# A change to a kernel

A Trainium2 kernel in raw Bass. Each change is traced through the code before it is run; then its result is given, and at the end why.

## The inputs

From the reference program:

~~~python
kernel_name = 'mk_flamingo_gated_d2_seqx_r8_8f299c'
~~~

The reference program's inputs, by name, type and shape:

~~~text
x: float32 [8, 128, 256]
ctx_2048: float32 [8, 128, 256]
g_xattn: float32 [2]
g_ffn: float32 [2]
L0_xattn_gamma: float32 []
L0_ffn_gate_w: float32 [256, 768]
L0_ffn_up_w: float32 [256, 768]
L0_ffn_down_w: float32 [768, 256]
L0_ffn_gate_scale: float32 [768]
L0_ffn_up_scale: float32 [768]
L0_ffn_down_scale: float32 [256]
L1_xattn_Wq: float32 [256, 256]
L1_xattn_bq: float32 [256]
L1_xattn_Wkv: float32 [256, 512]
L1_xattn_bkv: float32 [512]
L1_xattn_Wp: float32 [256, 256]
L1_xattn_bp: float32 [256]
L1_ffn_Wr: float32 [256, 12]
L1_ffn_br: float32 [12]
L1_ffn_w1: float32 [12, 256, 640]
L1_ffn_b1: float32 [12, 640]
L1_ffn_w2: float32 [12, 640, 256]
L1_ffn_b2: float32 [12, 256]
L1_ffn_Wp1: float32 [256, 128]
L1_ffn_bp1: float32 [128]
L1_ffn_Wp2: float32 [128, 1]
L1_ffn_bp2: float32 [1]
~~~

## The kernel

This version passes the check below. Parts that the changes do not touch are left out, as marked.

~~~python
from contextlib import ExitStack
import concourse.bass as bass
from concourse import mybir
F32 = mybir.dt.float32
F16 = mybir.dt.float16
BF16 = mybir.dt.bfloat16
F8 = mybir.dt.float8e4
I32 = mybir.dt.int32
U32 = mybir.dt.uint32
ALU = mybir.AluOpType
ACT = mybir.ActivationFunctionType
AX = mybir.AxisListType
P = 128
MAGIC = 12582912.0
UP = 256.0
UP2 = UP * UP
HUP = 64.0
OFF16 = 1024.0
EPS = 1e-5
# ... lines 20 to 22 left out
):
    NB, S, D = x.shape
    KC = D // P
    T = NB * S
    F = gate_w.shape[1]
    FT = F // P
    HA = 8
    NJ = HA // 2
    H = 16
    HD = D // H
    NPAIR = H // 2
# ... lines 34 to 41 left out
    with ExitStack() as stack:
        def sb(name, shape, dt=F32):
            return stack.enter_context(nc.sbuf_tensor(name, shape, dt))
# ... lines 45 to 53 left out
        def sem(name):
            return stack.enter_context(nc.semaphore(name))
        slot = [stack.enter_context(nc.psum_tensor(f"slot{i}", [P, 1024], F32)) for i in range(2)]
        tbank = [stack.enter_context(nc.psum_tensor(f"tbank{i}", [P, 512], F32)) for i in range(2)]
        obank = stack.enter_context(nc.psum_tensor("obank", [P, 512], F32))
        mbank = stack.enter_context(nc.psum_tensor("mbank", [P, 512], F32))
        scratch = sb("scratch", [P, 9600])
        stage = sb("stage", [P, 2 * KC * F + FT * D])
        xs = sb("xs", [P, NB, D])
# ... lines 63 to 70 left out
        dsb = sb("dsb", [P, D])
        bqb = sb("bqb", [P, D])
# ... lines 73 to 82 left out
        half_gs = sb("half_gs", [P, FT])
# ... lines 84 to 96 left out
        wg = wffn16[:, 0:KC * F].rearrange("p (k f) -> p k f", k=KC)
        wu = wffn16[:, KC * F:2 * KC * F].rearrange("p (k f) -> p k f", k=KC)
        wd = wffn16[:, 2 * KC * F:].rearrange("p (t d) -> p t d", t=FT)
        identf = sb("identf", [P, P])
        identh = sb("identh", [P, P], F16)
# ... lines 102 to 109 left out
        sel = sb("sel", [P, 2, P], BF16)
# ... lines 111 to 129 left out
        vout = sb("vout", [P, KC])
# ... lines 131 to 137 stand in the diff
        csb = sb("csb", [P, D])
        qh = sb("qh", [P, 2, D], F16)
        ql = sb("ql", [P, 2, D], F16)
        kh = sb("kh", [P, D], F16)
        kl = sb("kl", [P, D], F16)
        vT = sb("vT", [P, KC, 2, P])
        msb = sb("msb", [P, 2, P])
        mT = sb("mT", [P, 2 * P], BF16)
        pA = view(stage, 0, [P, NJ, 2, KC, D])
        rz = sb("rz", [P, D])
# ... lines 148 to 153 stand in the diff
        fl = sb("fl", [P, FT, P], F16)
        yb = sb("yb", [P, D])
        qf = sb("qf", [P, D])
        qam = sb("qam", [P, H])
        qsc = sb("qsc", [P, H])
# ... lines 159 to 161 left out
        qT = sb("qT", [P, NPAIR, P], BF16)
        nmx = sb("nmx", [P, H])
# ... lines 164 to 166 left out
        NE = 4
        ex_flat = sb("ex_flat", [P, NE * T])
        ex = view(ex_flat, 0, [P, NE, T])
        p16 = sb("p16", [P, NE, T], F16)
        pT = sb("pT", [P, 2, NB, P], BF16)
# ... lines 172 to 236 left out
        ffn_read = sem("ffn_read")
# ... lines 238 to 240 left out
        var_ready = [sem(f"var_ready{i}") for i in range(4)]
        rstd_ready = [sem(f"rstd_ready{i}") for i in range(4)]
        xn_ready = [sem(f"xn_ready{i}") for i in range(4)]
        turned = {k: sem(f"turned_{k}") for k in ("ffn", "q", "out", "moe")}
        high_ready = {k: sem(f"high_ready_{k}") for k in ("ffn", "q", "out", "moe")}
        low_ready = {k: sem(f"low_ready_{k}") for k in ("ffn", "q", "out", "moe")}
        ctx_copied = sem("ctx_copied")
        ctx_turned = sem("ctx_turned")
        vT_ready = sem("vT_ready")
        qk_split = sem("qk_split")
        smax_filled = sem("smax_filled")
        max_ready = sem("max_ready")
        max_turned = sem("max_turned")
        mT_ready = sem("mT_ready")
        sexp_filled = sem("sexp_filled")
        pA_ready = sem("pA_ready")
        uz_filled = sem("uz_filled")
        uz_read = sem("uz_read")
        ffn_filled = sem("ffn_filled")
        tanh_ready = sem("tanh_ready")
# ... lines 261 to 266 stand in the diff
        qT_ready = sem("qT_ready")
# ... lines 268 to 271 left out
        exp_ready = sem("exp_ready")
# ... lines 273 to 279 left out
        proj_read = sem("proj_read")
# ... lines 281 to 303 left out
        act_waited = sem("act_waited")
# ... lines 305 to 341 stand in the diff
            rest = [i for i in range(H) if i not in BY_DVE]
            return pT_by_act, len(rest) * b + rest.index(h) + 1
# ... lines 344 to 349 stand in the diff
        block = stack.enter_context(nc.Block())
        @block.sync
        def _(sp):
            sp.dma_start(cs[:, :, :], ctx.rearrange("b s d -> s b d")).then_inc(in_x, 16)
            sp.dma_start(xs[:, :, :], x.rearrange("b s d -> s b d")).then_inc(in_x, 16)
# ... lines 355 to 406 left out
        def _(pool):
# ... lines 408 to 419 left out
            def root(n, k):
                pool.wait_ge(var_ready[k], n + 1)
                nc.gpsimd.tensor_tensor(rstd[:, k:k + 1], ve[:, k:k + 1], neg_half[:, 0:1],
                                        ALU.pow).then_inc(rstd_ready[k], 1)
            def round_probs(b, h):
                pool.wait_ge(exp_ready, H * b + h + 1)
# ... lines 426 to 432 stand in the diff
                    pool.wait_ge(negmax_ready, H * b + s + 1)
                    nc.gpsimd.tensor_tensor(nb[:, s:s + 1], nmx[:, s:s + 1], qsc[:, s:s + 1],
                                            ALU.mult).then_inc(bias_ready, 1)
                    if s >= 1:
# ... lines 437 to 456 stand in the diff
                for par in range(2):
# ... lines 458 to 465 left out
                    nc.gpsimd.tensor_tensor(w2l[par][:, :, :], w2f[par][:, :, :], w2h[par][:, :, :],
                                            ALU.subtract).then_inc(w_split[par], 1)
        @block.tensor
        def _(pe):
            mm = nc.tensor.matmul
            def split_mm(dst, a, al, w, wl_, extra=()):
                n = len(a)
                last = None
                for k in range(n):
                    for lhs, rhs in ((a[k], w[k]), (a[k], wl_[k]), (al[k], w[k])):
                        first = k == 0 and lhs is a[0] and rhs is w[0]
                        last = mm(dst, lhs, rhs, start=first, stop=(k == n - 1 and lhs is al[k]))
                return last
# ... lines 479 to 530 left out
                last.then_inc(done, 1)
# ... lines 532 to 569 stand in the diff
                    for par in range(2):
# ... lines 571 to 577 stand in the diff
                                          stop=(par == 1 and t == 1))
                last.then_inc(uz_filled, 1)
# ... lines 580 to 596 stand in the diff
                pe.wait_ge(fuse_ready, n + 1)
                for i in range(FT):
                    for part in (fh, fl):
                        last = mm(mbank[:, 0:D], part[:, i, :], wd[:, i, :],
                                  start=(i == 0 and part is fh), stop=(i == FT - 1 and part is fl))
# ... lines 602 to 633 stand in the diff
                if h == 0 and not first:
# ... lines 635 to 639 left out
            def turn_out(n):
                pe.wait_ge(o_normed, n + 1)
                turn(on, turned["out"])
            def project(n):
# ... lines 644 to 710 stand in the diff
                values_c(L, h - 1, False)
# ... lines 712 to 715 left out
            pe.wait_ge(low_ready["moe"], NB)
# ... lines 717 to 777 left out
        def _(act):
# ... lines 779 to 794 left out
            fn(wffn8, wffn[:, :], ACT.Copy, saturate=False).then_inc(ffn_w8, 1)
# ... lines 796 to 801 left out
            for c in range(KC):
                act.wait_ge(v_turned, c + 1)
                fn(vint[:, :, c * P:(c + 1) * P], tb16[c], ACT.Copy).then_inc(kv_placed, 1)
# ... lines 805 to 811 stand in the diff
                src = mbank[:, 0:D].rearrange("p (t j a d) -> p t j a d", t=KC, j=NJ, a=2)
                for par in range(2):
                    dst = vT[:, :, par, :].rearrange("p t (j a d) -> p t j a d", j=NJ, a=2)
                    last = fn(dst[:, :, :, par, :], src[:, :, :, par, :], ACT.Copy)
                last.then_inc(vT_ready, 1)
# ... lines 817 to 836 stand in the diff
                    last = fn(oh[:, k, :], mbank[:, k * P:(k + 1) * P], ACT.Identity, scale=vout[:, k:k + 1])
                last.then_inc(high_ready["out"], 1)
            def high_moe(n):
                act.wait_ge(turned["moe"], n + 1)
                act.sem_inc(act_waited, 1)
                fn(th_all[:, :, bass.ts(n, P)], mbank[:, 0:D].rearrange("p (k t) -> p k t", k=KC), ACT.Copy,
                   scale=UP).then_inc(high_ready["moe"], 1)
            def move_probs(b, h):
# ... lines 845 to 897 stand in the diff
            high_moe(NB - 1)
            act.wait_ge(diff_ready, 1)
            fn(el[:, :, :], dl[:, :, :], ACT.Exp).then_inc(exps_ready, 1)
            act.wait_ge(diff_ready, 2)
            fn(ep[:, :, :], dp[:, :, :], ACT.Exp).then_inc(exps_ready, 1)
# ... lines 903 to 922 left out
        def _(dve):
# ... lines 924 to 1028 left out
            for c in range(KC):
                last = ts(vq[:, c, :], vf[:, c, :], MAGIC, None, ALU.subtract)
# ... lines 1031 to 1046 stand in the diff
                    last = stt(out=dst[:, k, :], in0=mbank[:, k * P:(k + 1) * P],
                               scalar=UP if scale is None else scale[:, k:k + 1], in1=high[:, k, :],
                               op0=ALU.mult, op1=ALU.subtract)
# ... lines 1050 to 1056 stand in the diff
                    ts(qh[:, par, :], xn[0][:, :], hmask[:, par:par + 1], None, ALU.mult)
                dve.drain()
                stt(out=kl[:, :], in0=csb[:, :], scalar=UP, in1=kh[:, :], op0=ALU.mult, op1=ALU.subtract)
                for par in range(2):
# ... lines 1061 to 1071 stand in the diff
                dve.drain()
                tt(uz[:, :], mbank[:, 0:D], rz[:, :], ALU.mult).then_inc(uz_read, 1)
# ... lines 1074 to 1107 stand in the diff
                ts(qsn[:, :], qam[:, :], 0.25 / 127.0, 1e-8, ALU.mult, ALU.max)
                dve.drain()
                nc.vector.reciprocal(qrs[:, :], qsn[:, :])
                dve.drain()
                tt(q3, q3, qrs[:, :].unsqueeze(2).to_broadcast([P, H, HD]), ALU.mult)
                dve.drain()
                ts(qf[:, :], qf[:, :], 0.25, MAGIC, ALU.mult, ALU.add)
                dve.drain()
# ... lines 1116 to 1130 stand in the diff
                tt(on[:, :].rearrange("p (h d) -> p h d", d=HD), obank[:, 0:D].rearrange("p (h d) -> p h d", d=HD),
                   rsm[:, :].unsqueeze(2).to_broadcast([P, H, HD]), ALU.mult).then_inc(o_normed, 1)
            def add_out(n):
                dve.wait_ge(proj_filled, n + 1)
                stt(out=yb[:, :], in0=mbank[:, 0:D], scalar=gate_c[:, :], in1=bpb[:, :], op0=ALU.mult,
                    op1=ALU.add).then_inc(proj_read, 1)
                dve.wait_ge(proj_read, n + 1)
                tt(xs[:, n, :], xs[:, n, :], yb[:, :], ALU.add)
                dve.drain()
            def low_moe(n):
                dve.wait_ge(high_ready["moe"], n + 1)
                tok = bass.ts(n, P)
                stt(out=tl_all[:, :, tok], in0=mbank[:, 0:D].rearrange("p (k t) -> p k t", k=KC), scalar=UP,
                    in1=th_all[:, :, tok], op0=ALU.mult, op1=ALU.subtract).then_inc(low_ready["moe"], 1)
            def take_scales(b):
                if not isinstance(b, int) or b > 0:
                    dve.wait_ge(exp_ready, H * b)
# ... lines 1148 to 1212 stand in the diff
            nc.vector.reciprocal(rsm[:, :], sm[:, :])
            dve.drain()
# ... lines 1215 to 1221 stand in the diff
                last = tt(lg[:, b, :], mbank[:, b * E:(b + 1) * E], brs[:, :], ALU.add)
# ... lines 1223 to 1232 left out
            tt(dl[:, :, E:E + TOPK], t8[:, :, 0:TOPK], top.to_broadcast([P, NB, TOPK]),
               ALU.subtract).then_inc(diff_ready, 1)
# ... lines 1235 to 1327 left out
def kernel(**inputs):
# ... lines 1329 to 1334 left out
    for name in _INS:
# ... lines 1336 to 1339 left out
        args.append(nc.dram_tensor(f"in_{name}_dram", a.shape, _mybir.dt.from_np(a.dtype), kind="ExternalInput").ap())
    for i, (shape, dtype) in enumerate(_OUTS):
        dt = _mybir.dt.from_np(_np.dtype(dtype))
        args.append(nc.dram_tensor(f"out_{i}_dram", shape, dt, kind="ExternalOutput").ap())
# ... lines 1344 to 1346 left out
~~~

## The check

Each version is built for the chip and then run in the instruction-level simulator with its race detector on. The run must end, and the outputs must be finite and agree with the reference within bounds. A version can fail by a data race, a semaphore race, a deadlock, NaN or inf, wrong values, a read of memory that it has not written, or a refusal by the build. The simulator fills memory that was never written with NaN and refuses most reads of bytes that still belong to an earlier tile.

## Change 1, to the kernel above

~~~diff
--- before.py
+++ after.py
@@ -131,7 +131,7 @@
         vq = view(scratch, 28672, [P, KC, T], BF16)
         vint = sb("vint", [P, NB, D], BF16)
         st6 = sb("st6", [P, 6])
-        mv = sb("mv", [P, 2])
+        mv = sb("mv", [P, 4, 2])
         ve = sb("ve", [P, 4])
         rstd = sb("rstd", [P, 4])
         xn = [sb(f"xn{k}", [P, D]) for k in range(4)]
@@ -148,6 +148,8 @@
         uz = sb("uz", [P, D])
         xh = sb("xh", [P, KC, P], F16)
         xl = sb("xl", [P, KC, P], F16)
+        xqh = sb("xqh", [P, KC, P], F16)
+        xql = sb("xql", [P, KC, P], F16)
         th = sb("th", [P, FT, P])
         fa = sb("fa", [P, FT, P])
         fh = sb("fh", [P, FT, P], F16)
@@ -261,6 +263,7 @@
         fuse_ready = sem("fuse_ready")
         down_filled = sem("down_filled")
         down_read = sem("down_read")
+        q_read = sem("q_read")
         q_filled = sem("q_filled")
         q_stacked = sem("q_stacked")
         q_turned = sem("q_turned")
@@ -305,37 +308,16 @@
         bias_placed = sem("bias_placed")
         Y_CREDIT = 2 * NB
         HF_BUFS = 4
-        EXTRA = {1: [("smax", 0), ("smax", 1)], 2: [("smax", 2), ("smax", 3)],
-                 3: [("sexp", 0), ("sexp", 1)], 4: [("sexp", 2), ("sexp", 3)],
-                 10: [("ffn", 0), ("ffn", 1)]}
-        def slot_order(last):
-            order = []
-            for st in range(H):
-                order.append(("att", st))
-                order += [] if last else EXTRA.get(st, [])
-            return order
-        ORDER = {False: slot_order(False), True: slot_order(True)}
-        FRONT_ORDER = [u for st in sorted(EXTRA) for u in EXTRA[st]]
-        BY_DVE = (3, 7, 11, 15)
-        def slot_of(use, where):
-            return where.index(use) % 2
-        def slot_free(eng, use, b, where, first):
-            i = where.index(use)
-            if i >= 2:
-                kind, k = where[i - 2]
-            elif first or where is FRONT_ORDER:
-                return
-            else:
-                kind, k = "att", H - 2 + i - H
-            if kind == "att":
-                eng.wait_ge(exp_ready, H * b + k + 1)
-            n = b + 1 if where is not FRONT_ORDER else b
-            if kind == "smax":
-                eng.wait_ge(max_ready, NJ * n + k + 1)
-            if kind == "sexp":
-                eng.wait_ge(pA_ready, NJ * n + k + 1)
-            if kind == "ffn":
-                eng.wait_ge(ffn_read, 2 * n + k + 1)
+        BY_DVE = (7, 15)
+        NU = 2 * NJ
+        FU = FT // 2
+        UNITS = {0: [("ffn", 0)], 1: [("ffn", 1)], 2: [("ffn", 2)],
+                 3: [("smax", 0), ("smax", 1)], 4: [("smax", 2), ("smax", 3)],
+                 5: [("smax", 4), ("smax", 5)], 6: [("smax", 6), ("smax", 7)],
+                 8: [("sexp", 0), ("sexp", 1)], 9: [("sexp", 2), ("sexp", 3)],
+                 10: [("sexp", 4), ("sexp", 5)], 11: [("sexp", 6), ("sexp", 7)]}
+        def units(s, has_a, has_b):
+            return [(kind, k) for kind, k in UNITS.get(s, []) if (has_b if kind == "ffn" else has_a)]
         def moved(b, h):
             if h in BY_DVE:
                 return pT_by_dve, len(BY_DVE) * b + sorted(BY_DVE).index(h) + 1
@@ -344,6 +326,8 @@
         mb16 = mbank[:, :].bitcast(BF16).rearrange("p (c t) -> p c t", t=P)
         th16 = [t[:, :].bitcast(F16).rearrange("p (c t) -> p c t", t=P) for t in tbank]
         tb16 = [t[:, :].bitcast(BF16).rearrange("p (c t) -> p c t", t=P) for t in tbank]
+        pbank, xbank = tbank
+        pb16 = th16[0]
         sb16 = [t[:, :].bitcast(BF16).rearrange("p (n c t) -> p n c t", n=2, t=P) for t in slot]
         NSMALL = 18
         NCONST = 5
@@ -426,7 +410,7 @@
                 pool.sem_inc(pool_waited, 1)
                 nc.gpsimd.tensor_scalar(p16[:, h % NE, :], ex[:, h % NE, :], 255.0, OFF16,
                                         ALU.mult, ALU.add).then_inc(p_rounded, 1)
-            def body(b, first, last):
+            def body(b, first, has_a, has_b):
                 for s in range(H):
                     if s == 0:
                         pool.wait_ge(qsc_ready, b + 1)
@@ -437,20 +421,21 @@
                         round_probs(b, s - 1)
                     elif not first:
                         round_probs(b - 1, H - 1)
-                    if s == 0 and not last:
-                        root(b + 1, 0)
-                    if s == 5 and not first:
+                    if s == 0 and has_a:
+                        root(b + 2, 0)
+                    if s == 4 and has_b:
+                        root(b + 1, 2)
+                    if s == 8 and not first:
                         root(b - 1, 3)
-                    if s == 7 and not last:
-                        root(b + 1, 1)
-                    if s == 12 and not last:
-                        root(b + 1, 2)
-            for k in range(3):
-                root(0, k)
-            body(0, True, False)
-            with pool.Fori(1, NB - 1) as b:
-                body(b, False, False)
-            body(NB - 1, False, True)
+                    if s == 13 and has_a:
+                        root(b + 2, 1)
+            for n, k in ((0, 0), (0, 1), (0, 2), (1, 0), (1, 1)):
+                root(n, k)
+            body(0, True, True, True)
+            with pool.Fori(1, NB - 2) as b:
+                body(b, False, True, True)
+            body(NB - 2, False, False, True)
+            body(NB - 1, False, False, False)
             round_probs(NB - 1, H - 1)
             root(NB - 1, 3)
             with pool.Fori(0, E // 2) as e2:
@@ -532,38 +517,39 @@
             def turn_ctx(n):
                 pe.wait_ge(ctx_copied, n + 1)
                 turn(csb, ctx_turned)
-            def scores_max(n, b, j, where):
-                if j == 0:
+            def scores_max(n, u):
+                j, par = u // 2, u % 2
+                if u == 0:
                     pe.wait_ge(qk_split, n + 1)
-                u = slot[slot_of(("smax", j), where)]
-                slot_free(pe, ("smax", j), b, where, False)
+                    if not isinstance(n, int) or n > 0:
+                        pe.wait_ge(ffn_read, FU * n)
+                else:
+                    pe.wait_ge(max_ready, NU * n + u)
                 r = slice(32 * j, 32 * j + 32)
-                for par in range(2):
-                    for t in range(2):
-                        c = par * 512 + t * 256
-                        last = mm(u[:, c:c + 256], qh[r, par, t * P:(t + 1) * P], kh[r, :], start=True, stop=True)
+                for t in range(2):
+                    last = mm(xbank[:, t * 256:t * 256 + 256], qh[r, par, t * P:(t + 1) * P], kh[r, :],
+                              start=True, stop=True)
                 last.then_inc(smax_filled, 1)
             def turn_max(n):
-                pe.wait_ge(max_ready, NJ * n + NJ)
+                pe.wait_ge(max_ready, NU * n + NU)
                 pe.wait_ge(vT_ready, n + 1)
                 for t in range(2):
                     last = nc.tensor.transpose(mbank[:, t * P:(t + 1) * P], msb[:, t, :], identf[:, :])
                 last.then_inc(max_turned, 1)
-            def scores_exp(n, b, j, where):
-                if j == 0:
+            def scores_exp(n, u):
+                j, par = u // 2, u % 2
+                if u == 0:
                     pe.wait_ge(mT_ready, n + 1)
-                u = slot[slot_of(("sexp", j), where)]
-                slot_free(pe, ("sexp", j), b, where, False)
+                else:
+                    pe.wait_ge(pA_ready, NU * n + u)
                 r = slice(32 * j, 32 * j + 32)
-                for par in range(2):
-                    for t in range(2):
-                        c = par * 512 + t * 256
-                        dst = u[:, c:c + 256]
-                        key = slice(t * P, (t + 1) * P)
-                        mm(dst, kh[r, key], qh[r, par, :], start=True, stop=False)
-                        mm(dst, kh[r, key], ql[r, par, :], start=False, stop=False)
-                        mm(dst, kl[r, key], qh[r, par, :], start=False, stop=False)
-                        last = mm(dst, sel[r, par, :], mT[r, :], start=False, stop=True)
+                for t in range(2):
+                    dst = xbank[:, t * 256:t * 256 + 256]
+                    key = slice(t * P, (t + 1) * P)
+                    mm(dst, kh[r, key], qh[r, par, :], start=True, stop=False)
+                    mm(dst, kh[r, key], ql[r, par, :], start=False, stop=False)
+                    mm(dst, kl[r, key], qh[r, par, :], start=False, stop=False)
+                    last = mm(dst, sel[r, par, :], mT[r, :], start=False, stop=True)
                 last.then_inc(sexp_filled, 1)
             def values_a(n):
                 for what in range(2):
@@ -571,7 +557,7 @@
                         for t in range(2):
                             for j in range(NJ):
                                 if what == 0 and par == 0 and t == 0:
-                                    pe.wait_ge(pA_ready, NJ * n + j + 1)
+                                    pe.wait_ge(pA_ready, NU * n + 2 * j + 2)
                                 lhs = vT[:, t, par, 32 * j:32 * j + 32] if what == 0 else ones_half[:, par, :]
                                 last = mm(mbank[32 * j:32 * j + 32, what * D:(what + 1) * D], lhs,
                                           pA[:, j, par, t, :], start=(par == 0 and t == 0),
@@ -580,17 +566,17 @@
             def turn_x(n, k, kind):
                 pe.wait_ge(xn_ready[k], n + 1)
                 turn(xn[k], turned[kind])
-            def ffn_up(n, b, half, where):
-                if half == 0:
+            def ffn_up(n, u):
+                if u == 0:
                     pe.wait_ge(low_ready["ffn"], n + 1)
-                u = slot[slot_of(("ffn", half), where)]
-                slot_free(pe, ("ffn", half), b, where, False)
-                for w, base in ((wg, 0), (wu, 512)):
-                    for i in range(FT // 2):
-                        f = (half * (FT // 2) + i) * P
+                else:
+                    pe.wait_ge(ffn_read, FU * n + u)
+                for w, base in ((wg, 0), (wu, 256)):
+                    for i in range(2):
+                        f = (2 * u + i) * P
                         for k in range(KC):
                             for part in (xh, xl):
-                                last = mm(u[:, base + i * P:base + (i + 1) * P], w[:, k, f:f + P], part[:, k, :],
+                                last = mm(xbank[:, base + i * P:base + (i + 1) * P], w[:, k, f:f + P], part[:, k, :],
                                           start=(k == 0 and part is xh), stop=(k == KC - 1 and part is xl))
                 last.then_inc(ffn_filled, 1)
             def ffn_down(n):
@@ -602,32 +588,35 @@
                 last.then_inc(down_filled, 1)
             def queries(n):
                 pe.wait_ge(low_ready["q"], n + 1)
-                split_mm(mbank[:, 0:D], [xh[:, k, :] for k in range(KC)], [xl[:, k, :] for k in range(KC)],
+                split_mm(mbank[:, 0:D], [xqh[:, k, :] for k in range(KC)], [xql[:, k, :] for k in range(KC)],
                          [wah[:, k, WQ] for k in range(KC)], [wal[:, k, WQ] for k in range(KC)]).then_inc(q_filled, 1)
-            def turn_q(n):
-                pe.wait_ge(q_stacked, n + 1)
-                for c in range(NPAIR):
+            def turn_q(n, half):
+                if half == 0:
+                    pe.wait_ge(q_stacked, n + 1)
+                for c in range(half * NPAIR // 2, (half + 1) * NPAIR // 2):
                     last = nc.tensor.transpose(mb16[:, c, :],
                                                qst[:, 2 * c:2 * c + 2, :].rearrange("p a b -> p (a b)"), identb[:, :])
                 last.then_inc(q_turned, 1)
-            def scores(b, s, where, first):
-                if s == 0:
-                    pe.wait_ge(qT_ready, b + 1)
-                u = slot[slot_of(("att", s), where)]
-                slot_free(pe, ("att", s), b, where, first)
+            def scores(b, s, first):
+                if s % (H // 2) == 0:
+                    pe.wait_ge(qT_ready, 2 * b + s // (H // 2) + 1)
+                if s >= 2:
+                    pe.wait_ge(exp_ready, H * b + s - 1)
+                elif not first:
+                    pe.wait_ge(exp_ready, H * (b - 1) + H + s - 1)
                 r = slice(64 * (s % 2), 64 * (s % 2) + 64)
                 for t in range(2):
-                    last = mm(u[:, t * 512:(t + 1) * 512], qT[r, s // 2, :],
+                    last = mm(slot[s % 2][:, t * 512:(t + 1) * 512], qT[r, s // 2, :],
                               kT[r, s // 2, t * 512:(t + 1) * 512], start=True, stop=True)
                 last.then_inc(att_filled, 1)
             def turn_probs(b, h, first):
                 pe.wait_ge(p_rounded, H * b + h + 1)
-                if h >= 2:
-                    pe.wait_ge(*moved(b, h - 2))
+                if h >= 1:
+                    pe.wait_ge(*moved(b, h - 1))
                 elif not first:
-                    pe.wait_ge(*moved(b - 1, H + h - 2))
+                    pe.wait_ge(*moved(b - 1, H - 1))
                 for c in range(NB):
-                    last = nc.tensor.transpose(th16[h % 2][:, c, :], p16[:, h % NE, c * P:(c + 1) * P], identh[:, :])
+                    last = nc.tensor.transpose(pb16[:, c, :], p16[:, h % NE, c * P:(c + 1) * P], identh[:, :])
                 last.then_inc(p_turned, 1)
             def values_c(b, h, first):
                 pe.wait_ge(*moved(b, h))
@@ -644,67 +633,110 @@
                 pe.wait_ge(low_ready["out"], n + 1)
                 split_mm(mbank[:, 0:D], [oh[:, k, :] for k in range(KC)], [ol[:, k, :] for k in range(KC)],
                          [wah[:, k, WP] for k in range(KC)], [wal[:, k, WP] for k in range(KC)]).then_inc(proj_filled, 1)
-            def body(b, first, last):
-                where = ORDER[last]
-                n, t = b + 1, b - 1
+            def m_use(b, s, first, has_a, has_b):
+                t, n, m = b - 1, b + 1, b + 2
+                if s == 0:
+                    if has_b:
+                        pe.wait_ge(low_ready["ffn"], n + 1)
+                    turn_q(b, 1)
+                if s == 2 and has_a:
+                    pe.wait_ge(qT_ready, 2 * b + 2)
+                    turn_ctx(m)
+                if s == 4 and has_b:
+                    pe.wait_ge(qT_ready, 2 * b + 2)
+                    if has_a:
+                        pe.wait_ge(vT_ready, m + 1)
+                    ffn_down(n)
+                if s == 5 and not first:
+                    pe.wait_ge(qT_ready, 2 * b + 2)
+                    if has_b:
+                        pe.wait_ge(down_read, n + 1)
+                    turn_out(t)
+                if s == 7 and has_a:
+                    if first:
+                        pe.wait_ge(down_read, n + 1)
+                    else:
+                        pe.wait_ge(low_ready["out"], t + 1)
+                    turn_max(m)
+                if s == 8 and not first:
+                    if has_a:
+                        pe.wait_ge(mT_ready, m + 1)
+                    project(t)
+                if s == 9 and has_b:
+                    if first:
+                        pe.wait_ge(mT_ready, m + 1)
+                    else:
+                        pe.wait_ge(proj_read, t + 1)
+                    turn_x(n, 2, "q")
+                if s == 10 and has_b:
+                    queries(n)
+                if s == 11 and not first:
+                    if has_b:
+                        pe.wait_ge(q_read, n + 1)
+                    turn_x(t, 3, "moe")
+                if s == 14 and has_b:
+                    if has_a:
+                        pe.wait_ge(uz_read, m + 1)
+                    else:
+                        pe.wait_ge(low_ready["moe"], t + 1)
+                    turn_q(n, 0)
+                if s == 15 and has_a:
+                    pe.wait_ge(qT_ready, 2 * n + 1)
+                    turn_x(m, 1, "ffn")
+            def body(b, first, has_a, has_b):
+                n, m, t = b + 1, b + 2, b - 1
                 for s in range(H):
-                    scores(b, s, where, first)
-                    if not last and s == 1:
-                        turn_ctx(n)
-                    if not last and s == 3:
-                        turn_max(n)
-                    if not first and s == 4:
-                        turn_out(t)
-                    if not first and s == 5:
-                        project(t)
-                    if not last and s == 6:
-                        if not first:
-                            pe.wait_ge(proj_read, t + 1)
-                        values_a(n)
-                    if not first and s == 8:
-                        if not last:
-                            pe.wait_ge(uz_read, n + 1)
-                        turn_x(t, 3, "moe")
-                    if not last and s == 9:
-                        if not first:
-                            pe.wait_ge(low_ready["moe"], t + 1)
-                        turn_x(n, 1, "ffn")
-                    if not last and s == 12:
-                        ffn_down(n)
-                    if not last and s == 13:
-                        turn_x(n, 2, "q")
-                    if not last and s == 14:
-                        queries(n)
-                    if not last and s == 15:
-                        turn_q(n)
+                    scores(b, s, first)
+                    m_use(b, s, first, has_a, has_b)
                     if s >= 3:
                         turn_probs(b, s - 3, first)
                     elif not first:
                         turn_probs(b - 1, H + s - 3, False)
-                    for kind, k in (EXTRA.get(s, []) if not last else []):
-                        {"smax": scores_max, "sexp": scores_exp, "ffn": ffn_up}[kind](n, b, k, where)
+                    todo = units(s, has_a, has_b)
+                    for unit in todo[:1]:
+                        extra(b, *unit)
                     if s >= 4:
                         values_c(b, s - 4, first)
                     elif not first:
                         values_c(b - 1, H + s - 4, False)
-            turn_ctx(0)
-            for j in range(NJ):
-                scores_max(0, 0, j, FRONT_ORDER)
-            turn_max(0)
-            for j in range(NJ):
-                scores_exp(0, 0, j, FRONT_ORDER)
-            values_a(0)
-            turn_x(0, 1, "ffn")
-            for half in range(2):
-                ffn_up(0, 0, half, FRONT_ORDER)
+                    for unit in todo[1:]:
+                        extra(b, *unit)
+                    if s == 12 and has_a:
+                        if first:
+                            pe.wait_ge(q_read, n + 1)
+                        else:
+                            pe.wait_ge(low_ready["moe"], t + 1)
+                        values_a(m)
+            def extra(b, kind, k):
+                if kind == "smax":
+                    scores_max(b + 2, k)
+                if kind == "sexp":
+                    scores_exp(b + 2, k)
+                if kind == "ffn":
+                    ffn_up(b + 1, k)
+            def front_a(n):
+                turn_ctx(n)
+                for u in range(NU):
+                    scores_max(n, u)
+                turn_max(n)
+                for u in range(NU):
+                    scores_exp(n, u)
+                values_a(n)
+                turn_x(n, 1, "ffn")
+            front_a(0)
+            for u in range(FU):
+                ffn_up(0, u)
             ffn_down(0)
             turn_x(0, 2, "q")
             queries(0)
-            turn_q(0)
-            body(0, True, False)
-            with pe.Fori(1, NB - 1) as b:
-                body(b, False, False)
-            body(NB - 1, False, True)
+            turn_q(0, 0)
+            pe.wait_ge(qT_ready, 1)
+            front_a(1)
+            body(0, True, True, True)
+            with pe.Fori(1, NB - 2) as b:
+                body(b, False, True, True)
+            body(NB - 2, False, False, True)
+            body(NB - 1, False, False, False)
             L = NB - 1
             for h in range(H - 3, H):
                 turn_probs(L, h, False)
@@ -805,7 +837,7 @@
             act.sem_inc(h_relu, 4)
             def high(n, kind, dst):
                 act.wait_ge(turned[kind], n + 1)
-                fn(dst, mbank[:, 0:D].rearrange("p (k t) -> p k t", k=KC), ACT.Copy,
+                fn(dst[:, :, :], mbank[:, 0:D].rearrange("p (k t) -> p k t", k=KC), ACT.Copy,
                    scale=UP).then_inc(high_ready[kind], 1)
             def place_values(n):
                 act.wait_ge(ctx_turned, n + 1)
@@ -817,20 +849,20 @@
             def negate_max(n):
                 act.wait_ge(max_turned, n + 1)
                 fn(mT[:, :], mbank[:, 0:2 * P], ACT.Copy, scale=-1.0).then_inc(mT_ready, 1)
-            def exp_a(n, j, where):
-                act.wait_ge(sexp_filled, NJ * n + j + 1)
-                fn(pA[:, j, :, :, :].rearrange("p a t q -> p (a t q)"), slot[slot_of(("sexp", j), where)][:, :],
+            def exp_a(n, u):
+                act.wait_ge(sexp_filled, NU * n + u + 1)
+                fn(pA[:, u // 2, u % 2, :, :].rearrange("p t q -> p (t q)"), xbank[:, :],
                    ACT.Exp, scale=0.25 / UP2).then_inc(pA_ready, 1)
-            def tanh_gate(n, half, where):
-                act.wait_ge(ffn_filled, 2 * n + half + 1)
-                u = slot[slot_of(("ffn", half), where)]
-                for i in range(FT // 2):
-                    f = half * (FT // 2) + i
-                    last = fn(th[:, f, :], u[:, i * P:(i + 1) * P], ACT.Tanh, scale=half_gs[:, f:f + 1])
+            def tanh_gate(n, u):
+                act.wait_ge(ffn_filled, FU * n + u + 1)
+                for i in range(2):
+                    f = 2 * u + i
+                    last = fn(th[:, f, :], xbank[:, i * P:(i + 1) * P], ACT.Tanh, scale=half_gs[:, f:f + 1])
                 last.then_inc(tanh_ready, 1)
-            def place_q(n):
-                act.wait_ge(q_turned, n + 1)
-                fn(qT[:, :, :], mb16, ACT.Copy).then_inc(qT_ready, 1)
+            def place_q(n, half):
+                act.wait_ge(q_turned, 2 * n + half + 1)
+                c = slice(half * NPAIR // 2, (half + 1) * NPAIR // 2)
+                fn(qT[:, c, :], mb16[:, c, :], ACT.Copy).then_inc(qT_ready, 1)
             def high_out(n):
                 act.wait_ge(turned["out"], n + 1)
                 for k in range(KC):
@@ -845,53 +877,60 @@
                 if h in BY_DVE:
                     return
                 act.wait_ge(p_turned, H * b + h + 1)
-                fn(pT[:, h % 2, :, :].rearrange("p c t -> p (c t)"), tbank[h % 2][:, :].bitcast(F16), ACT.Copy,
+                fn(pT[:, h % 2, :, :].rearrange("p c t -> p (c t)"), pbank[:, :].bitcast(F16), ACT.Copy,
                    bias=-OFF16).then_inc(pT_by_act, 1)
-            def exp_c(b, s, where):
+            def exp_c(b, s):
                 act.wait_ge(bias_ready, H * b + s + 1)
-                fn(ex[:, s % NE, :], slot[slot_of(("att", s), where)][:, :], ACT.Exp, scale=qsc[:, s:s + 1],
+                fn(ex[:, s % NE, :], slot[s % 2][:, :], ACT.Exp, scale=qsc[:, s:s + 1],
                    bias=nb[:, s:s + 1], accum_out=sm[:, s:s + 1]).then_inc(exp_ready, 1)
-            def body(b, first, last):
-                where = ORDER[last]
-                n, t = b + 1, b - 1
+            def extra(b, kind, k):
+                if kind == "sexp":
+                    exp_a(b + 2, k)
+                if kind == "ffn":
+                    tanh_gate(b + 1, k)
+            def body(b, first, has_a, has_b):
+                n, m, t = b + 1, b + 2, b - 1
                 for s in range(H):
-                    if not last and s == 2:
-                        place_values(n)
-                    if not last and s == 3:
-                        negate_max(n)
-                    if not first and s == 4:
+                    if s == 0:
+                        place_q(b, 1)
+                    if s == 3 and has_a:
+                        place_values(m)
+                    if s == 5 and not first:
                         high_out(t)
-                    if not first and s == 8:
+                    if s == 8 and has_a:
+                        negate_max(m)
+                    if s == 9 and has_b:
+                        high(n, "q", xqh)
+                    if s == 11 and not first:
                         high_moe(t)
-                    if not last and s == 9:
-                        high(n, "ffn", xh[:, :, :])
-                    if not last and s == 13:
-                        high(n, "q", xh[:, :, :])
-                    if not last and s == 15:
-                        place_q(n)
+                    if s == 14 and has_b:
+                        place_q(n, 0)
+                    if s == 15 and has_a:
+                        high(m, "ffn", xh)
                     if s >= 3:
                         move_probs(b, s - 3)
                     elif not first:
                         move_probs(b - 1, H + s - 3)
-                    exp_c(b, s, where)
-                    for kind, k in (EXTRA.get(s, []) if not last else []):
-                        if kind == "sexp":
-                            exp_a(n, k, where)
-                        if kind == "ffn":
-                            tanh_gate(n, k, where)
-            place_values(0)
-            negate_max(0)
-            for j in range(NJ):
-                exp_a(0, j, FRONT_ORDER)
-            high(0, "ffn", xh[:, :, :])
-            for half in range(2):
-                tanh_gate(0, half, FRONT_ORDER)
-            high(0, "q", xh[:, :, :])
-            place_q(0)
-            body(0, True, False)
-            with act.Fori(1, NB - 1) as b:
-                body(b, False, False)
-            body(NB - 1, False, True)
+                    exp_c(b, s)
+                    for unit in units(s, has_a, has_b):
+                        extra(b, *unit)
+            def front_a(n):
+                place_values(n)
+                negate_max(n)
+                for u in range(NU):
+                    exp_a(n, u)
+                high(n, "ffn", xh)
+            front_a(0)
+            for u in range(FU):
+                tanh_gate(0, u)
+            high(0, "q", xqh)
+            place_q(0, 0)
+            front_a(1)
+            body(0, True, True, True)
+            with act.Fori(1, NB - 2) as b:
+                body(b, False, True, True)
+            body(NB - 2, False, False, True)
+            body(NB - 1, False, False, False)
             for h in range(H - 3, H):
                 move_probs(NB - 1, h)
             high_out(NB - 1)
@@ -1031,16 +1070,16 @@
             last.then_inc(v_rounded, 1)
             dve.wait_ge(ffn_w8, 1)
             nc.vector.tensor_copy(wffn16[:, :], wffn8).then_inc(ffn_w16, 1)
-            def layernorm(n, k):
-                tile = xs[:, bass.ds(n, 1), :].rearrange("p o d -> p (o d)")
-                nc.vector.bn_stats(st6[:, :], tile)
-                dve.drain()
-                nc.vector.bn_aggr(mv[:, :], st6[:, :])
-                dve.drain()
-                ts(ve[:, k:k + 1], mv[:, 1:2], EPS, None, ALU.add).then_inc(var_ready[k], 1)
+            def stats(n, k):
+                nc.vector.bn_stats(st6[:, :], xs[:, bass.ds(n, 1), :].rearrange("p o d -> p (o d)"))
+                dve.drain()
+                nc.vector.bn_aggr(mv[:, k, :], st6[:, :])
+                dve.drain()
+                ts(ve[:, k:k + 1], mv[:, k, 1:2], EPS, None, ALU.add).then_inc(var_ready[k], 1)
+            def norm(n, k):
                 dve.wait_ge(rstd_ready[k], n + 1)
-                ts(xn[k][:, :], tile, mv[:, 0:1], rstd[:, k:k + 1], ALU.subtract,
-                   ALU.mult).then_inc(xn_ready[k], 1)
+                ts(xn[k][:, :], xs[:, bass.ds(n, 1), :].rearrange("p o d -> p (o d)"), mv[:, k, 0:1],
+                   rstd[:, k:k + 1], ALU.subtract, ALU.mult).then_inc(xn_ready[k], 1)
             def low(n, kind, dst, high, scale=None):
                 dve.wait_ge(high_ready[kind], n + 1)
                 for k in range(KC):
@@ -1050,7 +1089,7 @@
                 last.then_inc(low_ready[kind], 1)
             def split_qk(n):
                 nc.vector.tensor_copy(csb[:, :], cs[:, n, :]).then_inc(ctx_copied, 1)
-                layernorm(n, 0)
+                norm(n, 0)
                 dve.drain()
                 ts(kh[:, :], csb[:, :], UP, None, ALU.mult)
                 for par in range(2):
@@ -1061,11 +1100,11 @@
                     last = stt(out=ql[:, par, :], in0=xn[0][:, :], scalar=hmask[:, par:par + 1], in1=qh[:, par, :],
                                op0=ALU.mult, op1=ALU.subtract)
                 last.then_inc(qk_split, 1)
-            def max_a(n, j, where):
-                dve.wait_ge(smax_filled, NJ * n + j + 1)
-                u = slot[slot_of(("smax", j), where)]
-                nc.vector.reduce_max(msb[:, :, 32 * j:32 * j + 2].rearrange("p t a -> p a t"),
-                                     u[:, :].rearrange("p (a t l) -> p a t l", a=2, t=2), AX.X).then_inc(max_ready, 1)
+            def max_a(n, u):
+                dve.wait_ge(smax_filled, NU * n + u + 1)
+                c = 32 * (u // 2) + u % 2
+                nc.vector.reduce_max(msb[:, :, c:c + 1].rearrange("p t a -> p (t a)"),
+                                     xbank[:, :].rearrange("p (t l) -> p t l", t=2), AX.X).then_inc(max_ready, 1)
             def add_a(n):
                 dve.wait_ge(uz_filled, n + 1)
                 nc.vector.reciprocal(rz[:, :], mbank[:, D:2 * D])
@@ -1074,34 +1113,34 @@
                 dve.wait_ge(uz_read, n + 1)
                 stt(out=xs[:, n, :], in0=uz[:, :], scalar=gate_a[:, :], in1=xs[:, n, :], op0=ALU.mult, op1=ALU.add)
                 dve.drain()
-            def fuse(n, half, where):
-                u = slot[slot_of(("ffn", half), where)]
-                part = slice(half * (FT // 2), (half + 1) * (FT // 2))
-                dve.wait_ge(tanh_ready, 2 * n + half + 1)
+            def fuse(n, u):
+                part = slice(2 * u, 2 * u + 2)
+                dve.wait_ge(tanh_ready, FU * n + u + 1)
                 stt(out=fa[:, part, :].rearrange("p f t -> p (f t)"),
-                    in0=th[:, part, :].rearrange("p f t -> p (f t)"), scalar=1.0, in1=u[:, 0:384],
+                    in0=th[:, part, :].rearrange("p f t -> p (f t)"), scalar=1.0, in1=xbank[:, 0:256],
                     op0=ALU.add, op1=ALU.mult)
                 dve.drain()
-                for i in range(FT // 2):
-                    f = half * (FT // 2) + i
+                for i in range(2):
+                    f = 2 * u + i
                     last = stt(out=fa[:, f, :], in0=fa[:, f, :], scalar=fuse_sc[:, f:f + 1],
-                               in1=u[:, 512 + i * P:512 + (i + 1) * P], op0=ALU.mult, op1=ALU.mult)
+                               in1=xbank[:, 256 + i * P:256 + (i + 1) * P], op0=ALU.mult, op1=ALU.mult)
                 last.then_inc(ffn_read, 1)
             def split_fused(n):
-                dve.wait_ge(ffn_read, 2 * n + 2)
+                dve.wait_ge(ffn_read, FU * n + FU)
                 nc.vector.tensor_copy(fh[:, :, :], fa[:, :, :])
                 dve.drain()
                 tt(fl[:, :, :], fa[:, :, :], fh[:, :, :], ALU.subtract).then_inc(fuse_ready, 1)
             def add_ffn(n):
                 dve.wait_ge(down_filled, n + 1)
-                tt(yb[:, :], mbank[:, 0:D], dsb[:, :], ALU.mult)
-                dve.drain()
+                tt(yb[:, :], mbank[:, 0:D], dsb[:, :], ALU.mult).then_inc(down_read, 1)
+                dve.wait_ge(down_read, n + 1)
                 tt(xs[:, n, :], xs[:, n, :], yb[:, :], ALU.add)
                 dve.drain()
             def quantise_q(n):
                 dve.wait_ge(q_filled, n + 1)
-                stt(out=qf[:, :], in0=mbank[:, 0:D], scalar=1.0 / UP2, in1=bqb[:, :], op0=ALU.mult, op1=ALU.add)
-                dve.drain()
+                stt(out=qf[:, :], in0=mbank[:, 0:D], scalar=1.0 / UP2, in1=bqb[:, :], op0=ALU.mult,
+                    op1=ALU.add).then_inc(q_read, 1)
+                dve.wait_ge(q_read, n + 1)
                 q3 = qf[:, :].rearrange("p (h d) -> p h d", d=HD)
                 nc.vector.tensor_reduce(qam[:, :], q3, op=ALU.max, axis=AX.X, apply_absolute_value=True)
                 dve.drain()
@@ -1116,15 +1155,15 @@
                 for part in range(3):
                     last = ts(qst[:, :, part * HD:(part + 1) * HD], q3, MAGIC, None, ALU.subtract)
                 last.then_inc(q_stacked, 1)
-            def max_c(b, s, where):
+            def max_c(b, s):
                 dve.wait_ge(att_filled, H * b + s + 1)
-                nc.vector.tensor_reduce(nmx[:, s:s + 1], slot[slot_of(("att", s), where)][:, :], op=ALU.max,
+                nc.vector.tensor_reduce(nmx[:, s:s + 1], slot[s % 2][:, :], op=ALU.max,
                                         axis=AX.X, negate=True).then_inc(negmax_ready, 1)
             def move_probs(b, h):
                 if h not in BY_DVE:
                     return
                 dve.wait_ge(p_turned, H * b + h + 1)
-                ts(pT[:, h % 2, :, :].rearrange("p c t -> p (c t)"), tbank[h % 2][:, :].bitcast(F16),
+                ts(pT[:, h % 2, :, :].rearrange("p c t -> p (c t)"), pbank[:, :].bitcast(F16),
                    -OFF16, None, ALU.add).then_inc(pT_by_dve, 1)
             def norm_out(n):
                 dve.wait_ge(pv_done, H * n + H)
@@ -1148,65 +1187,80 @@
                     nc.vector.reciprocal(rsm[:, :], sm[:, :])
                     dve.drain()
                 nc.vector.tensor_copy(qsc[:, :], qsn[:, :]).then_inc(qsc_ready, 1)
-            def body(b, first, last):
-                where = ORDER[last]
-                n, t = b + 1, b - 1
+            def extra(b, kind, k):
+                if kind == "smax":
+                    max_a(b + 2, k)
+            def body(b, first, has_a, has_b):
+                n, m, t = b + 1, b + 2, b - 1
                 for s in range(H):
-                    if not first and s == 4:
+                    if s == 4 and not first:
                         norm_out(t)
-                    max_c(b, s, where)
+                    max_c(b, s)
                     if s == 0:
                         take_scales(b)
                     if s >= 3:
                         move_probs(b, s - 3)
                     elif not first:
                         move_probs(b - 1, H + s - 3)
-                    for kind, k in (EXTRA.get(s, []) if not last else []):
-                        if kind == "smax":
-                            max_a(n, k, where)
-                    if not last and s == 0:
-                        split_qk(n)
-                    if not first and s == 4:
+                    if 1 <= s <= FU and has_b:
+                        fuse(n, s - 1)
+                    if s == FU and has_b:
+                        split_fused(n)
+                    for unit in units(s, has_a, has_b):
+                        extra(b, *unit)
+                    if s == 0 and has_a:
+                        stats(m, 0)
+                    if s == 1 and has_a:
+                        split_qk(m)
+                    if s == 4 and has_b:
+                        add_ffn(n)
+                        stats(n, 2)
+                    if s == 5 and has_b:
+                        norm(n, 2)
+                    if s == 5 and not first:
                         low(t, "out", ol, oh, vout)
-                    if not first and s == 5:
+                    if s == 8 and not first:
                         add_out(t)
-                        layernorm(t, 3)
-                    if not last and s == 7:
-                        add_a(n)
-                        layernorm(n, 1)
-                    if not first and s == 8:
+                        stats(t, 3)
+                    if s == 9 and not first:
+                        norm(t, 3)
+                    if s == 9 and has_b:
+                        low(n, "q", xql, xqh)
+                    if s == 10 and has_b:
+                        quantise_q(n)
+                    if s == 11 and not first:
                         low_moe(t)
-                    if not last and s == 9:
-                        low(n, "ffn", xl, xh)
-                    if not last and s == 10:
-                        fuse(n, 0, where)
-                    if not last and s == 11:
-                        fuse(n, 1, where)
-                        split_fused(n)
-                    if not last and s == 12:
-                        add_ffn(n)
-                        layernorm(n, 2)
-                    if not last and s == 13:
-                        low(n, "q", xl, xh)
-                    if not last and s == 14:
-                        quantise_q(n)
-            split_qk(0)
-            for j in range(NJ):
-                max_a(0, j, FRONT_ORDER)
-            add_a(0)
-            layernorm(0, 1)
-            low(0, "ffn", xl, xh)
-            for half in range(2):
-                fuse(0, half, FRONT_ORDER)
+                    if s == 13 and has_a:
+                        add_a(m)
+                        stats(m, 1)
+                    if s == 14 and has_a:
+                        norm(m, 1)
+                    if s == 15 and has_a:
+                        low(m, "ffn", xl, xh)
+            def front_a(n):
+                stats(n, 0)
+                split_qk(n)
+                for u in range(NU):
+                    max_a(n, u)
+                add_a(n)
+                stats(n, 1)
+                norm(n, 1)
+                low(n, "ffn", xl, xh)
+            front_a(0)
+            for u in range(FU):
+                fuse(0, u)
             split_fused(0)
             add_ffn(0)
-            layernorm(0, 2)
-            low(0, "q", xl, xh)
+            stats(0, 2)
+            norm(0, 2)
+            low(0, "q", xql, xqh)
             quantise_q(0)
-            body(0, True, False)
-            with dve.Fori(1, NB - 1) as b:
-                body(b, False, False)
-            body(NB - 1, False, True)
+            front_a(1)
+            body(0, True, True, True)
+            with dve.Fori(1, NB - 2) as b:
+                body(b, False, True, True)
+            body(NB - 2, False, False, True)
+            body(NB - 1, False, False, False)
             for h in range(H - 3, H):
                 move_probs(NB - 1, h)
             dve.wait_ge(exp_ready, H * NB)
@@ -1215,7 +1269,8 @@
             norm_out(NB - 1)
             low(NB - 1, "out", ol, oh, vout)
             add_out(NB - 1)
-            layernorm(NB - 1, 3)
+            stats(NB - 1, 3)
+            norm(NB - 1, 3)
             low_moe(NB - 1)
             dve.wait_ge(logits_filled, 1)
             for b in range(NB):
~~~

### Trace

1. Hunks in order.
- `mv` grows to [P,4,2]. New `xqh`, `xql` and the semaphore `q_read`.
- The slot-order tables go. `BY_DVE=(7,15)`, `NU=8`, `FU=FT//2` and `UNITS` arrive.
- `pbank, xbank = tbank`: probabilities turn in `tbank[0]` only, and smax/sexp/ffn move to `tbank[1]`.
- Pool: `root` calls are moved, and the loop is now `Fori(1, NB-2)` with two tails.
- PE: the unit functions now write `xbank`, `turn_q` and `qT_ready` come in halves, `m_use` orders `mbank`, and `front_a` is new.
- ACT and DVE: matching rewrites. `layernorm` splits into `stats`/`norm`, and `down_read` and `q_read` are incremented.

2. Sizes. `u[:, 0:384]` gives FT=6, so FU=3, matching the three ffn units. `mbank[:, D:2*D]` and the 256-wide score matmuls give D=256, KC=2. T=1024 gives NB=8. `pb16` holds 8×128 F16 = 2 KiB, one bank. SBUF grows by 1 KiB plus 24 B. The total cannot be formed.

3. Does `xbank` pass cleanly between uses?
- Smax u waits `max_ready >= 8n+u`, and u=0 waits `ffn_read >= 3n`. For `front_a(1)` that is 3, all of `fuse(0,·)`. For body b (n=b+2) it is 3(b+2), through `fuse(b+1,2)`.
- Sexp u=0 waits `mT_ready`, which follows `turn_max`, which waited `max_ready >= 8n+8`.
- Different row tiles (`r`) write the same bank, but each unit waits for the reader of the previous unit.
- `ffn_up(n,0)` follows `values_a(n)` on PE, which waited `pA_ready >= 8n+8`.
- `tanh_gate` and `fuse` read the bank in turn through `tanh_ready`. The next `ffn_up` waits `ffn_read >= 3n+u`.
- The chain is complete.

4. Can the queues deadlock? Body 0 by hand.
- s=0: PE `scores(0,0)` needs `qT_ready>=1` (front). `turn_q(0,1)` needs `low_ready["ffn"]>=2` (`front_a(1)`). ACT `place_q(0,1)` needs `q_turned>=2`. DVE runs `max_c`, `take_scales`, `stats(2,0)`. Pool runs `nb`, then `root(2,0)` with `var_ready[0]>=3`.
- s=1: DVE `fuse(1,0)` needs `tanh_ready>=4`, given by ACT after `exp_c(0,0)`.
- s=3: DVE runs `fuse(1,2)` before `max_a(2,0)`, so PE's `ffn_read>=6` is reachable.
- s=4: `ffn_down(1)` needs `vT_ready>=3` (ACT s=3) and `fuse_ready>=2` (DVE s=3). Pool `root(1,2)` waits for `stats(1,2)`, which depends only on `ffn_down`.
- s=7: `turn_max` needs `max_ready>=24` from DVE s=6. ACT negates at s=8.
- s=8: `scores` needs `qT_ready>=2`.
- s=12 to 15: `values_a`, then DVE s=13 `add_a`, Pool s=13 `root`, DVE s=14 `norm`, PE s=15 `turn_x`.
- `turn_probs(b,h)` waits `moved(b,h-1)`, issued one step earlier. For h=7, DVE moves at s=10 after `max_c(b,10)`, and PE issues `scores(b,10)` before that turn.
- Every wait has its producer upstream. The counts also hold for b=3 (`qT_ready` 7 then 8) and for b=7 (15, 16).

5. `mbank` order in a middle body (b=3).
- The uses run: `turn_q(3,1)`, `turn_ctx(5)`, `ffn_down(4)`, `turn_out(2)`, `turn_max(5)`, `project(2)`, `turn_x q`, `queries(4)`, `turn_x moe`, `values_a(5)`, `turn_q(4,0)`, `turn_x ffn`.
- Each waits on the last reader: `low_ready["ffn"]>=5`, `qT_ready>=8`, `vT_ready>=6`, `down_read>=5`, `low_ready["out"]>=3`, `mT_ready>=6`, `proj_read>=3`, `low_ready["q"]>=5`, `q_read>=5`, `low_ready["moe"]>=3`, `uz_read>=6`, `qT_ready>=9`.
- No link is missing.

6. Tails.
- b=6 (no has_a): `project(5)` waits `low_ready["out"]` itself, and `turn_q(7,0)` waits `low_ready["moe"]>=6`.
- b=7, s=0: `turn_q(7,1)` has no `low_ready` wait. The last reader was `place_q(7,0)`, and `scores(7,0)` waited `qT_ready>=15` just before.
- b=7, s=11: `turn_x(6,3)` waits `xn_ready[3]>=7`, which follows `add_out`'s own `proj_read` wait.

7. Front. `turn_x(0,2)` waits `xn_ready[2]`, which follows the `down_read` wait. `turn_q(0,0)` waits `q_stacked`, which follows `q_read`. `front_a(1)` waits `qT_ready>=1`. `ffn_down(0)` follows `low_ready["ffn"]`. Each write to `mbank` therefore comes after its reader.

8. Is `qT` overwritten while in use?
- `place_q(b,1)` writes pairs 4 to 7, last read by `scores(b-1,15)`. `q_turned` fires on a transpose issued later on PE. The Trainium skill's "TensorE: Matmul & The Clock Gate" says matmuls finish in program order, so the reads are done.
- `place_q(n,0)` at s=14 replaces pairs 0 to 3, last read at s=7.
- `qst` is rewritten at DVE s=10. `turn_q(b,1)` read it at s=0, ahead of `queries`, whose `q_filled` gates `quantise_q`.

9. `qsn`. `take_scales(b)` copies it at s=0, and `quantise_q(b+1)` rewrites it at s=10 with drains between. `front_a(1)` does not touch it.

10. Single `pbank`.
- `turn_probs(b,h)` waits for the move of h-1.
- The `pT[h%2]` overwrite is gated by `p_turned(h)`, issued at s=h+3. `values_c(h-2)` was issued at s=h+2 on PE, so it completes first.
- `moved`: 14 ACT and 2 DVE moves per batch, with indices derived from `BY_DVE`.

11. DVE neighbours.
- `bn_stats` rewrites `st6` only after the drain behind `bn_aggr`.
- `norm` reads `mv[:,k]` after `rstd_ready`.
- `mv[:,k]` and `ve` are rewritten one body later, past drains and the `rstd_ready` wait.
- `fuse(n,u)` writes disjoint parts of `fa`, and `split_fused` waits `ffn_read>=3n+3`.
- `split_qk(m)` rewrites `csb`, `kh`, `qh` at s=1. Their PE readers ran before `values_a(m-1)`, and DVE observed `uz_filled` in `add_a(m-1)`.
- `xh` is rewritten at ACT s=15 behind `turned["ffn"]`, later on PE than `ffn_up`. `xqh` follows the same pattern against `queries`, and `high` writes it before `low` reads it.

12. ACT writes.
- `th` parts: `tanh_gate(n,u)` follows `ffn_filled`. DVE's earlier reads lie behind the `ffn_read>=3n` wait in `scores_max`. For n=7, that wait came in body 5 (21, through `fuse(6,2)`).
- `exp_a` writes `pA` after `sexp_filled`, later on PE than `values_a(m-1)`.
- `place_values` and `negate_max` are likewise gated by later PE instructions.
- `fh`/`fl` are rewritten only after DVE waited `down_filled`.

13. `msb`. `max_a` writes column 32j+par for both t, the same cells as the old `32j:32j+2`, from the same layout per parity. `turn_max(m-1)` precedes `scores_max(m)` on PE.

14. Is `tbank` still busy from setup at the first `xbank` write?
- Setup reads `tb16[c]` on ACT (`kv_placed`). Those copies precede `place_values(0)` in ACT's queue, but `scores_max(0,0)` waits only `qk_split>=1`.
- Previously the front wrote `slot`, which setup also uses (`sb16`), so a guard may exist there. The PE setup lines that decide this are left out.

15. Weighing.
- No printed line shows an unordered access, a cycle or a miscount.
- The riskiest new access is `turn_q(7,1)` writing `mbank` with no wait of its own. It is closed by `pe.wait_ge(qT_ready, 2 * b + s // (H // 2) + 1)` in `scores`.
- The open point is step 14, which would be a PSUM race if the unprinted setup lacks a wait. The forecast is a pass.

Verdict before the run: it passes the check (chance of passing: 66 in 100).

### Result

The version passed the check.

## Why change 1 passed

A near version deadlocked:

~~~text
DeadlockException: Deadlock detected!
simulate(): machine quiescent with 9 timeline(s) still parked — deadlock:
  Core 0: ACT waits for PE, PE waits for ACT.
  The program has branches, so an instruction said to be still to come may never run.
  Core 0: ACT is stuck at I-4193 (Activation, kernel.py:880): p_turned (Sem179) is 21 and must be >= 22. PE I-1709 (Matmult, kernel.py:619) adds 1 on each pass of its loop, and PE is stuck in that loop at I-2052; 50 more instructions would add to it.
[cut]
~~~

From that version to this one:

~~~diff
--- before.py
+++ after.py
@@ -892,8 +892,4 @@
                 n, m, t = b + 1, b + 2, b - 1
                 for s in range(H):
-                    if s >= 3:
-                        move_probs(b, s - 3)
-                    elif not first:
-                        move_probs(b - 1, H + s - 3)
                     if s == 0:
                         place_q(b, 1)
@@ -912,4 +908,8 @@
                     if s == 15 and has_a:
                         high(m, "ffn", xh)
+                    if s >= 3:
+                        move_probs(b, s - 3)
+                    elif not first:
+                        move_probs(b - 1, H + s - 3)
                     exp_c(b, s)
                     for unit in units(s, has_a, has_b):
~~~

The tight spot is step 8 of every body that is not `first` and has `has_a`. There PE runs `pe.wait_ge(mT_ready, m + 1)` and `project(t)` inside `m_use`, before `turn_probs(b, s - 3, first)`. ACT alone increments `mT_ready`, in `negate_max(m)`, also at `s == 8`. ACT's `move_probs` waits for `p_turned`.

The rule comes from the code: each engine's waits block in program order, so ACT must issue `negate_max(m)` before that step's `move_probs`. This version does so, with `if s == 8 and has_a: negate_max(m)` above `move_probs(b, s - 3)`.

The near version put `move_probs` first (hunks 1 and 2). The message has ACT needing `p_turned` >= 22 and seeing 21. With `H * b + h + 1` = 22, b=1 and h=5, so s=8. ACT waited for `turn_probs(1, 5)`. PE could reach it only after `mT_ready` >= 4 (m=3), which needed `negate_max(3)`, queued on ACT behind the stuck move. The message is cut before it names the wait at I-2052, but it says PE waits for ACT. Of PE's printed waits on ACT between `turn_probs(1, 4)` and `turn_probs(1, 5)`, only this one is unmet: the move of (1, 3), `qT_ready` >= 4 and `exp_ready` >= 23 all come from ACT steps before s=8.

Body 0 escaped because `s == 8 and not first` skips the wait. Its own `mT_ready` waits come after `turn_probs(0, 5)`. The chip was not run.

The trace in hindsight. The forecast was right. Steps 3, 5 and 6 carried it, and their semaphore counts recount correctly. The deadlock check missed the tightest place. Step 4 walked body 0, which skips the s=8 wait. Step 5 listed `mT_ready>=6` without testing it against ACT's order, and step 15 named `turn_q(7,1)` instead.

One claim in step 4 is false: `stats(1,2)` "depends only on `ffn_down`". DVE first runs `max_c(0,4)`, `max_a(2,2)` and `max_a(2,3)`, which wait for `att_filled` >= 5 and `smax_filled` >= 19 and 20.

Step 2 inferred its sizes from slices. Step 14 rested on left-out lines; the pass settles its `tbank` doubt for the simulator only.

To carry over. When a software-pipelined raw Bass schedule is rearranged, walk the within-step order of each engine's waits for a body where the `not first` branches are live, not just the first body. Check that a producer such as `negate_max` is not queued behind a wait on something its consumer issues later in the same step.
